# Four-layer graph network over sparse neighbour lists, with a dense fallback

A Trainium2 kernel in raw Bass, and a series of changes to it. Each change is traced through the code, then its result is given.

The 3327 nodes are handled as 26 tiles of 128 rows, the last with 127. ScalarE turns each adjacency tile into marks, and VectorE finds up to 16 neighbours per row, ranks the rows by neighbour count and builds index lists, so that tile `t` needs only `SLOTS[t]` gathered rows per node. For each of four layers, gpsimd gathers rows of the DRAM table `T[l]` into the 32-slot ring `GB`, VectorE and TensorE combine them, and in the first three ScalarE forms the rows that fill the next table. Row `N` of a table stands in for nodes without neighbours and row `N + 1` for empty list slots. Named semaphores order everything, and a flag computed from the lists sends unsuitable inputs to the `dense` program.

## The inputs

The reference program's inputs, by name, type and shape:

~~~text
x: float32 [3327, 512]
adj: int32 [3327, 3327]
L0_gnn_W_self: float32 [512, 512]
L0_gnn_b_self: float32 [512]
L0_gnn_W_nb: float32 [512, 512]
L0_gnn_b_nb: float32 [512]
L0_gnn_W_comb: float32 [1024, 512]
L0_gnn_b_comb: float32 [512]
L1_gnn_W: float32 [8, 512, 64]
L1_gnn_a: float32 [8, 128]
L2_gnn_W: float32 [4, 128, 128]
L2_gnn_a: float32 [4, 256]
L3_gnn_W: float32 [512, 512]
L3_gnn_a1: float32 [512]
L3_gnn_a2: float32 [512]
~~~

## The kernel

This version passes the check below. Parts that the changes do not touch are left out, as marked.

~~~python
import concourse.bass as bass
from concourse import mybir
from contextlib import ExitStack
N, D, P = 3327, 512, 128
NT = 26
LAST = N - (NT - 1) * P
NEG = -9000000000000000.0
HEADS = [1, 8, 4, 1]
FP32 = mybir.dt.float32
I32 = mybir.dt.int32
BF16 = mybir.dt.bfloat16
FP16 = mybir.dt.float16
U32 = mybir.dt.uint32
ALU = mybir.AluOpType
ACT = mybir.ActivationFunctionType
AX = mybir.AxisListType
NK = 16
LROW = 20
NSEG = 5
SEG = 666
PART = SEG + 8
HALF = 256
ROW = 2 * HALF + 8
WIDE = 2 * HALF + 16
LOW = -1e30
GUESS = float(0x5F3759DF - (1 << 30) - (1 << 22))
TILES_WITH = [26, 25, 21, 16, 11, 7, 4, 2, 1, 1, 1, 1, 1, 1, 1]
SLOTS = [sum(t < n for n in TILES_WITH) for t in range(NT)]
TOTAL = sum(SLOTS)
ORDER = [t for pair in zip([24, 23, 22, 21, 20, 19, 18, 17, 16, 15, 14, 13], [1, 2, 3, 4, 0, 5, 6, 7, 8, 9, 10, 11]) for t in pair] + [12, 25]
FIRST = [sum(SLOTS[t] for t in ORDER[:s]) for s in range(NT + 1)]
NS = 32
class Signals(dict):
    def __init__(self, nc, ctx, prefix):
        super().__init__()
        self.nc, self.ctx, self.prefix = nc, ctx, prefix
    def __missing__(self, name):
        self[name] = self.ctx.enter_context(self.nc.semaphore(self.prefix + name))
        return self[name]
class Steps:
    def __init__(self, e, sem):
        self.e, self.sem, self.n = e, sem, 0
    def __call__(self, instruction):
        instruction.then_inc(self.sem, 1)
        self.n += 1
    def wait(self):
        if self.n:
            self.e.wait_ge(self.sem, self.n)
def rows(t):
    return min(P, N - t * P)
def pieces(t):
    return [(0, P)] if t < NT - 1 else [(0, 112), (112, LAST)]
def places():
    base, before, held, at = {}, {}, [None] * NS, 0
    for l in range(4):
        for s, t in enumerate(ORDER):
            if at + SLOTS[t] > NS:
                at = 0
            base[l, s] = at
            for k in range(SLOTS[t]):
                before[l, s, k] = held[at]
                held[at] = (l, s, k)
                at += 1
    return base, before
def dense(nc, ctx, g, dr):
    f, WE, st, ident = g["f"], g["WE"], g["small"], g["ident"]
    S = Signals(nc, ctx, "n_")
# ... lines 68 to 70 left out
    WH = f(13312, NT * D).rearrange("p (t o) -> p t o", o=D)
    base = 13312 * 2
    DB, U = f(base, N), f(base + 3328, N)
    ADJ = f(base + 6656, N).bitcast(I32)
    V = f(base + 9984, N)
    PT = f(base + 13312, NT * P).rearrange("p (t i) -> p t i", i=P)
    WDB = f(base + 13312, 4 * P).rearrange("p (k i) -> p k i", i=P)
    assert base + 13312 + NT * P <= g["arena_words"]
    XT, YT, VT, H, HT, BI = (f(base + D * k, D) for k in range(6))
    W = f(base + 3328, 4 * D).rearrange("p (k o) -> p k o", k=4)
# ... lines 81 to 83 left out
    def got(e, name):
        e.wait_ge(S[name], 1)
        e.sem_clear(S[name])
    def step(e, name, instruction):
        instruction.then_inc(S[name], 1)
        e.wait_ge(S[name], 1)
        e.sem_clear(S[name])
    def sync(e):
        def at(i):
            return bass.ds(nc.s_assert_within(i * P - ((i + 7) >> 5), 0, N - P, skip_runtime_bounds_check_because="i < 26"), P)
        def move(dst, src, **how):
            e.dma_start(dst, src, **how).then_inc(S["moved"], 16)
            e.wait_ge(S["moved"], 16)
            e.sem_clear(S["moved"])
# ... lines 98 to 109 left out
        for l in range(4):
            NH, F = HEADS[l], D // HEADS[l]
# ... lines 112 to 148 left out
    def tensor(e):
        def product(w, n):
            for k in range(4):
                last = e.matmul(ps[:, 0:n], HT[:, k * P:(k + 1) * P], w(k), start=k == 0, stop=k == 3)
            return last
        for l in range(4):
            NH, F = HEADS[l], D // HEADS[l]
            if l == 0:
                got(e, "tensor_turn")
                e.matmul(ps, ones[0:1, :], brow[0:1, 0, :], start=True, stop=True).then_inc(S["vector_turn"], 1)
            with e.Fori(0, NT):
                got(e, "tensor_turn")
# ... lines 161 to 188 left out
    def vector(e):
        def v(instruction):
            step(e, "v_step", instruction)
# ... lines 192 to 207 left out
        for l in range(4):
            NH, F = HEADS[l], D // HEADS[l]
# ... lines 210 to 267 left out
    def scalar(e):
        for l in range(4):
# ... lines 270 to 275 left out
            for h in range(HEADS[l] if l else 0):
                with e.Fori(0, NT):
                    got(e, "scalar_turn")
                    e.activation(U, U, ACT.Exp, bias=st[:, 11:12], accum_out=st[:, 10:11]).then_inc(S["vector_turn"], 1)
    def gpsimd(e):
        pass
    return dict(sync=sync, tensor=tensor, vector=vector, scalar=scalar, gpsimd=gpsimd)
def edges(nc, ctx, g, dr):
    f, psum = g["f"], g["psum"]
    ident, WE = g["ident"], g["WE"]
    S = Signals(nc, ctx, "s_")
    at = [0]
    def take(n, shape=None, dt=None):
        v = f(at[0], n)
        at[0] += n
        if dt is not None:
            v = v.bitcast(dt)
        return v if shape is None else v.rearrange(shape[0], **shape[1])
    by_tile = lambda n: ("p (t c) -> p t c", dict(t=NT))
    X = take(NT * D, ("p (t o) -> p t o", dict(o=D)))
    WLF = [take(4 * WIDE) for _ in range(2)]
    W0 = [w[:, 0:4 * D].rearrange("p (k o) -> p k o", k=4) for w in WLF]
    WL = [w.rearrange("p (k a o) -> p k a o", k=4, a=2) for w in WLF]
    R, LR = take(NT * LROW, by_tile(LROW)), take(NT * LROW, by_tile(LROW))
    IDX, IDP, NID = take(NT * NK, by_tile(NK), U32), take(NT * NK, by_tile(NK), U32), take(NT, None, U32)
    EMPTY, SHARE = (take(NT * NK, by_tile(NK)) for _ in range(2))
    SM = take(2 * NT * 8, ("p (a t h) -> p a t h", dict(a=2, h=8)))
    COUNT, DEG, RDEG, CAP = take(NT), take(NT), take(NT), take(NT)
    HS = take(4 * NT, ("p (k t) -> p k t", dict(k=4)))
    B3, ones16 = take(HALF, None, BF16), take(P // 2, None, BF16)
    UPPER = take(P)
    NCL = NK + 1
    CLASS = take(NCL)
    KIND, AHEAD, ONES = take(NCL * NT), take(NCL * NT + 1), take(NCL * NT)
    RANK, RANK8 = take(NT), take(NT * 8, ("p (t c) -> p t c", dict(c=8)))
    RANKI, TILEI, TILEF, ADDR = take(NT, None, I32), take(NT, None, I32), take(NT), take(NT, None, U32)
    PICK, COLUMN, CAND2, tmp16 = take(NSEG * 8, None, U32), take(NSEG * 8), take(NSEG * 8), take(NK)
    START, EIGHT = take(NSEG), take(4, None, FP16)
    ST6, MV = take(NT * 6, ("p (t c) -> p t c", dict(c=6))), take(NT * 2, ("p (t c) -> p t c", dict(c=2)))
    RS, NM, HV, TT = take(NT), take(NT), take(NT), take(NT)
    hsum, mrow, fl, LONE = take(4), take(ROW), take(5), take(NT - 1)
    small = [take(20) for _ in range(2)]
    H = take(D)
    HT = [take(D, ("p (k i) -> p k i", dict(k=4))) for _ in range(2)]
    WO = [take(WIDE) for _ in range(2)]
    VO = take(D)
    ring = at[0]
    GB = take(NS * WIDE, ("p (n o) -> p n o", dict(o=WIDE)))
    after = at[0]
    at[0] = ring
    S1, S2, PA, PB = (take(4 * D, ("p (k o) -> p k o", dict(k=4))) for _ in range(4))
    MARK = [take(NSEG * PART // 2, None, FP16) for _ in range(2)]
    AB = WO[1][:, 0:D]
    assert at[0] <= after
    at[0] = after
    ADJ = [take(NSEG * SEG) for _ in range(2)]
    assert at[0] <= g["arena_words"], at[0]
    at[0] = after
    XV = [take(2 * D) for _ in range(3)]
    E = [take(NK * 8) for _ in range(2)]
    most, rden = take(8), take(8)
    Y = [take(D) for _ in range(2)]
    assert at[0] <= g["arena_words"], at[0]
    p_t, p_small, p_bias = psum[:, 1, :], psum[:, 4, :], psum[:, 3, :]
    p_prep, p_own = [psum[:, 5, :], psum[:, 6, :]], [psum[:, 2, :], psum[:, 3, :]]
    p_before, p_count = psum[:, 0, 0:NCL * NT], psum[:, 7, 0:NCL * NT]
    p_num = [psum[:, 2, :], psum[:, 3, :], psum[:, 0, :]]
    p_wh, p_sc = psum[:, 6:8, 0:HALF + 8], psum[:, 5, 0:16]
# ... lines 344 to 347 left out
    JOBS = [[] for _ in range(NT + 1)]
    for w, job in work:
        spent += w
        JOBS[next(t for t in range(NT + 1) if t == NT or spent <= total * (t + 1) / 34)].append(job)
    JOBS[16].append(("turn", 3))
    BANKS = [("turn", 0), ("mix", 0), ("turn", 1), ("mix", 1), ("turn", 3)]
    GROUPS = [(0, 5), (5, 13), (13, NT)]
    REDUCES = {7: (1, 0), 9: (1, 1), 12: (2, 0), 14: (2, 1), 18: (3, 0), 20: (3, 1)}
    NORMS = {2: 0, 5: 1, 8: 2}
    BASE, BEFORE = places()
    STEP_OF_LAST = ORDER.index(NT - 1)
    SETUP = dict(ident=2, xpad=3, mark=7, eight=8, start=9, id=11, upper=13, mrow=18, ones=19, we=20, ones16=21, classes=22, line=23,
                 sm=24, cap=24 + len(set(SLOTS)))
    def bank(kind, which, k):
        return 4 * BANKS.index((kind, which)) + k
    def wait_pieces(e, name, t, n):
        e.wait_ge(S[name + "_0"], 16 * n)
        if t == NT - 1:
            e.wait_ge(S[name + "_1"], 16)
    def start_pieces(e, name, t, dst, src):
        for q, (a, b) in enumerate(pieces(t)):
            e.dma_start(dst(a, b), src(a, b)).then_inc(S[f"{name}_{q}"], 16)
    def wait_gather(e, l, s):
        e.wait_ge(S[f"gather{s % 8}"], 16 * (l * sum(SLOTS[t] for t in ORDER[s % 8::8]) + sum(SLOTS[t] for t in ORDER[s % 8:s + 1:8])))
    def wait_used(e, l, s, k):
        n = FIRST[s] + k + 1
        if l == 0:
            e.wait_ge(S["added"], n)
        elif l < 3:
            e.wait_ge(S["summed"], (l - 1) * TOTAL + n)
        else:
            e.wait_ge(S["blended"], n)
    def wait_num_read(e, l, s):
        if l < 3:
            e.wait_ge(S["x_new"], l * NT + s + 1)
        else:
            e.wait_ge(S["y"], s + 1)
    def wait_products(e, m):
        if m < NT:
            e.wait_ge(S["own_self"], m + 1)
        else:
            e.wait_ge(S["proj"], m - NT + 1)
    def wait_stored(e, l, s):
        e.wait_ge(S[f"stored{s % 2}"], 16 * (l * NT // 2 + s // 2 + 1))
        if s == STEP_OF_LAST:
            e.wait_ge(S["stored_end"], 16 * (l + 1))
    def halves(v):
        return v.rearrange("p (a o) -> p a o", a=2)
    def sync(e):
        def load_adj(t):
            if t >= 2:
                e.wait_ge(S["mark"], t - 1)
            if t == NT - 1:
                e.wait_ge(S["adjpad"], 1)
            buf = ADJ[t % 2].bitcast(I32)
            start_pieces(e, f"adj{t % 2}", t, lambda a, b: buf[a:b, 0:N], lambda a, b: dr["adj"][t * P + a:t * P + b, :])
        def load_x(k):
            a, b = GROUPS[k]
            b = min(b, NT - 1)
            e.dma_start(X[:, a:b, :], dr["x"][a * P:b * P, :].rearrange("(t p) o -> p t o", p=P)).then_inc(S[f"x{k}"], 16)
            if k == 2:
                e.wait_ge(S["setup"], SETUP["xpad"])
                t = NT - 1
                start_pieces(e, "xc", t, lambda a, b: X[a:b, t, :], lambda a, b: dr["x"][t * P + a:t * P + b, :])
        def keep_x(k):
            a, b = GROUPS[k]
            b = min(b, NT - 1)
            e.wait_ge(S[f"x{k}"], 16)
            e.dma_start(dr["XV"][a * P:b * P, D:2 * D].rearrange("(t p) o -> p t o", p=P), X[:, a:b, :]).then_inc(S["x_kept"], 16)
            if k == 2:
                t = NT - 1
                wait_pieces(e, "xc", t, 1)
                for a, b in pieces(t):
                    e.dma_start(dr["XV"][t * P + a:t * P + b, D:2 * D], X[a:b, t, :]).then_inc(S["x_kept"], 16)
        e.dma_start(g["brow"][0:1, 1, :], dr["b_comb"].rearrange("(a n) -> a n", a=1)).then_inc(S["bcomb"], 16)
        load_adj(0)
        e.dma_start(PA, dr["W_nb"].rearrange("(k p) o -> p k o", p=P)).then_inc(S["pa0"], 16)
        e.dma_start(PB, dr["W_comb"][D:2 * D, :].rearrange("(k p) o -> p k o", p=P)).then_inc(S["pb0"], 16)
        e.dma_start(g["bcol"], dr["b_nb"].rearrange("(k p) -> p k", p=P), allow_slow_non_contiguous=True).then_inc(S["bcol0"], 16)
        load_adj(1)
        load_x(0)
        e.wait_ge(S["setup"], SETUP["mrow"])
        e.dma_start(dr["T"][0][N:N + 1, :], mrow[0:1, :]).then_inc(S["zero"], 16)
        for l, p in enumerate((32, 64, 64, 96)):
            e.dma_start(dr["T"][l][N + 1:N + 2, :], mrow[p:p + 1, :]).then_inc(S["empty_row"], 16)
            if l:
                e.dma_start(dr["T"][l][N:N + 1, :], mrow[0:1, :]).then_inc(S["zero"], 16)
        for t in range(NT + 1):
            if t + 2 < NT:
                load_adj(t + 2)
            if t in (1, 3):
                load_x((t + 1) // 2)
            if t in (6, 7, 8):
                keep_x(t - 6)
            for job in JOBS[t]:
                if job[0] == "own" and job[3]:
# ... lines 444 to 452 left out
        for l in range(4):
# ... lines 454 to 471 left out
            if l < 2:
                e.wait_ge(S["mrow"], l + 1)
                e.dma_start(dr["T"][l + 1][N:N + 1, :], mrow[0:1, :]).then_inc(S["mean_out"], 16)
            elif l == 2:
                e.wait_ge(S["hsum"], 3)
                e.dma_start(dr["T"][3][N, 0:D].rearrange("(k p) -> p k", p=P), hsum, allow_slow_non_contiguous=True).then_inc(S["mean_out"], 16)
                e.dma_start(dr["T"][3][N:N + 1, D:ROW], mrow[0:1, HALF:HALF + 8]).then_inc(S["mean_out"], 16)
        for k in range(5):
            e.wait_ge(S[f"pw{k}"], 16)
        e.wait_ge(S["pb_out"], 16)
        e.wait_ge(S["out"], 16 * NT)
    def tensor(e):
        def prep_bank(n, fn):
            if n >= 2:
                e.wait_ge(S["bank_out"], n - 1)
            for c in range(3):
                fn(p_prep[n % 2], c)
            fn(p_prep[n % 2], 3).then_inc(S["bank_in"], 1)
        def turn(which):
            src = S2 if which == 3 else PA
            e.wait_ge(S["w3" if which == 3 else f"pa{which}"], 16)
            e.wait_ge(S["setup"], SETUP["ident"])
            for k in range(4):
                prep_bank(bank("turn", which, k),
                          lambda to, c: e.transpose(to[:, c * P:(c + 1) * P], src[:, c, k * P:(k + 1) * P], ident))
        def mix(which, k):
            w = (PB, S2)[which]
            e.wait_ge(S["bank_out"], bank("turn", which, 3) + 1)
            e.wait_ge(S[f"pb{which}"], 16)
            prep_bank(bank("mix", which, k),
                      lambda to, c: e.matmul(to, S1[:, c, k * P:(k + 1) * P], w[:, c, :], start=c == 0, stop=c == 3))
        def bias(which):
            w = (PB, S2)[which]
            e.wait_ge(S[f"bcol{which}"], 16)
            e.wait_ge(S[f"pb{which}"], 16)
            for c in range(4):
                last = e.matmul(p_bias[0:1, :], g["bcol"][:, c:c + 1], w[:, c, :], start=which == 0 and c == 0, stop=False)
            last.then_inc(S["bias_mm"], 1)
            if which:
                e.wait_ge(S["bcomb"], 16)
                e.wait_ge(S["setup"], SETUP["ones"])
                e.matmul(p_bias[0:1, :], g["ones"][0:1, 0:1], g["brow"][0:1, 1, :], start=False, stop=True).then_inc(S["bias_sum"], 1)
        def turn_rows(src, n, m):
            if m:
                e.wait_ge(S["ht"], m)
            for k in range(4):
                last = e.transpose(p_t[:, k * P:k * P + n], src[0:n, k * P:(k + 1) * P], ident[0:n, 0:n])
            last.then_inc(S["tr"], 1)
        def node_tr(t, m, src=None):
            e.wait_ge(S["h"], m + 1)
            turn_rows(H if src is None else src, rows(t), m)
        def own(t, which, part):
            n = rows(t)
            if t == 0 and which == part == 0:
                node_tr(0, 0)
            if part == 0:
                e.wait_ge(S["ht"], t + 1)
                e.wait_ge(S["bank_out"], bank("mix", which, 3) + 1)
                if which:
                    e.wait_ge(S["b3"], 3 * 16)
                    e.wait_ge(S["setup"], SETUP["ones16"])
                elif t == 0:
                    e.wait_ge(S["bias_row"], 1)
                if t:
                    e.wait_ge(S[("own_row", "v_row")[which]], t)
            for k in (2 * part, 2 * part + 1):
                last = e.matmul(p_own[which][0:n, :], HT[t % 2][:, k, 0:n], W0[which][:, k, :], start=k == 0, stop=k == 3 and which == 0)
            if part and which == 0:
                last.then_inc(S["own_nb"], 1)
            if part and which:
                e.matmul(p_own[1][0:n, :], ones16[0:3, 0:n], B3[0:3, :], start=False, stop=True).then_inc(S["own_self"], 1)
            if (which, part) == (0, 0) and t + 1 < NT:
                node_tr(t + 1, t + 1)
        def do(job):
            if job[0] == "turn":
                turn(job[1])
            elif job[0] == "mix":
                mix(job[1], job[2])
            elif job[0] == "bias":
                bias(job[1])
            else:
                own(job[1], job[2], job[3])
# ... lines 554 to 556 left out
        e.wait_ge(S["kinds"], 1)
        e.wait_ge(S["setup"], SETUP["upper"])
        e.matmul(p_before, UPPER, KIND, start=True, stop=True)
        e.matmul(p_count, g["ones"], KIND, start=True, stop=True).then_inc(S["counts"], 1)
        for job in JOBS[NT]:
            do(job)
        def products(l, s, k):
            t, m = ORDER[s], (l + 1) * NT + s
            n, ht = rows(t), HT[m % 2]
            if k == 0:
                e.wait_ge(S["ht"], m + 1)
                if s == 0:
                    e.wait_ge(S[f"wl{l}"], 32)
                    e.wait_ge(S["we"], 2)
                if m == NT:
                    e.wait_ge(S["ranked"], 1)
# ... lines 573 to 578 left out
        def scores_of(s):
            t, m = ORDER[s], 3 * NT + s
            n = rows(t)
            e.wait_ge(S["ht"], m + 1)
            e.wait_ge(S["scored_row"], m - NT)
            for k in range(4):
                last = e.matmul(p_sc[0:n, :], HT[m % 2][:, k, 0:n], WE[:, 2, k, :], start=k == 0, stop=k == 3)
            last.then_inc(S["proj"], 1)
        def sums(l, s, k):
# ... lines 588 to 595 left out
            e.matmul(p_num[s % 3].rearrange("p (a o) -> p a o", a=2), ident, halves(GB[:, BASE[l, s] + k, :])[:, :, 0:HALF],
                     start=k == 0, stop=k == SLOTS[ORDER[s]] - 1).then_inc(S["summed"], 1)
        def mean(l):
            e.wait_ge(S["hsum"], l + 1)
            for a in range(2):
                for k in range(4):
                    last = e.matmul(p_t[0:1, a * HALF:(a + 1) * HALF], hsum[:, k:k + 1], WL[l][:, k, a, 0:HALF], start=k == 0, stop=k == 3)
            last.then_inc(S["mean"], 1)
            e.wait_ge(S["mrow"], l + 1)
        for r in range(2, NT + 2):
            node_tr(ORDER[r - 2], NT + r - 2)
            for k in range(4):
                products(0, r - 2, k)
        e.wait_ge(S["fl"], 1)
        e.matmul(p_small[:, 0:1], g["ones"], fl[:, 4:5], start=True, stop=True).then_inc(S["flag_mm"], 1)
        mean(0)
        for l in (1, 2):
            for r in range(1, NT + 4):
                if 0 <= r - 4 < NT:
                    node_tr(ORDER[r - 4], (l + 1) * NT + r - 4, None if l == 1 else WO[(r - 4) % 2])
                n = SLOTS[ORDER[r - 1]] if r - 1 < NT else 0
                for k in range(max(n, 4)):
                    if k < n:
                        sums(l, r - 1, k)
                    if l == 1 and k < 4 and 0 <= r - 4 < NT:
                        products(l, r - 4, k)
                if l == 2 and 0 <= r - 4 < NT:
                    scores_of(r - 4)
            if l == 1:
                mean(1)
        for s, t in enumerate(ORDER):
            m, n = 4 * NT + s, rows(t)
            e.wait_ge(S["blended"], FIRST[s + 1])
            turn_rows(Y[s % 2], n, m)
            e.wait_ge(S["ht"], m + 1)
            if s == 0:
                e.wait_ge(S["w_end"], 16)
            if s >= 3:
                wait_num_read(e, 3, s - 3)
            else:
                wait_num_read(e, 2, NT - 1)
            for k in range(4):
                last = e.matmul(p_num[s % 3][0:n, :], HT[m % 2][:, k, 0:n], W0[0][:, k, :], start=k == 0, stop=k == 3)
            last.then_inc(S["proj"], 1)
    def scalar(e):
        def turn(which):
            if which == 1:
                e.wait_ge(S["bank_in"], bank("mix", 0, 3) + 1)
            if which == 3:
                e.wait_ge(S["pw3"], 16)
                e.wait_ge(S["scored"], 4)
            for k in range(4):
                n = bank("turn", which, k)
                e.wait_ge(S["bank_in"], n + 1)
                e.activation(S1[:, k, :], p_prep[n % 2], ACT.Copy).then_inc(S["bank_out"], 1)
        def mix(which, k):
            n = bank("mix", which, k)
            e.wait_ge(S["bank_in"], n + 1)
            e.activation(W0[which][:, k, :], p_prep[n % 2], ACT.Copy).then_inc(S["bank_out"], 1)
        def bias(which):
            if which:
                e.wait_ge(S["bias_sum"], 1)
                e.activation(g["brow"][0:1, 0, :], p_bias[0:1, :], ACT.Copy).then_inc(S["bias_row"], 1)
        def node_h(to, t, m, scale, shift):
            n = rows(t)
            if m:
                e.wait_ge(S["tr"], m)
            e.activation(to[0:n, 0:D], X[0:n, t, :], ACT.Relu, bias=shift[0:n, :], scale=scale[0:n, :]).then_inc(S["h"], 1)
        def first_h(t):
            e.wait_ge(S["ln0"], [a <= t < b for a, b in GROUPS].index(True) + 1)
            node_h(H, t, t, RS[:, t:t + 1], NM[:, t:t + 1])
        def node_ht(t, m, summed=True):
            n = rows(t)
            ht = HT[m % 2]
            e.wait_ge(S["tr"], m + 1)
            if m >= 2:
                wait_products(e, m - 2)
            if not summed:
                e.activation(ht[:, :, 0:n], p_t.rearrange("p (k i) -> p k i", k=4)[:, :, 0:n], ACT.Copy).then_inc(S["ht"], 1)
                return
            for k in range(4):
                last = e.activation(ht[:, k, 0:n], p_t[:, k * P:k * P + n], ACT.Copy, accum_out=HS[:, k, t:t + 1])
            last.then_inc(S["ht"], 1)
        def own(t, which, part):
            n = rows(t)
            if t == 0 and which == part == 0:
                first_h(0)
                node_ht(0, 0, False)
                first_h(1)
            if part and which == 0:
                e.wait_ge(S["own_nb"], t + 1)
                if t:
                    wait_pieces(e, "tout", t - 1, t)
                e.activation(WO[0][0:n, 0:D], p_own[0][0:n, :], ACT.Copy).then_inc(S["own_row"], 1)
            if part and which:
                e.wait_ge(S["own_self"], t + 1)
                if t:
                    wait_pieces(e, "vout", t - 1, t)
                e.activation(VO[0:n, :], p_own[1][0:n, :], ACT.Copy).then_inc(S["v_row"], 1)
            if (which, part) == (0, 0) and t + 1 < NT:
                node_ht(t + 1, t + 1, False)
                if t + 2 < NT:
                    first_h(t + 2)
        def mark(t):
            wait_pieces(e, f"adj{t % 2}", t, t // 2 + 1)
            if t >= 2:
                e.wait_ge(S["scan"], t - 1)
            else:
                e.wait_ge(S["setup"], SETUP["mark"])
            e.activation(MARK[t % 2].rearrange("p (s n) -> p s n", s=NSEG)[:, :, 0:SEG], ADJ[t % 2].bitcast(I32).rearrange("p (s n) -> p s n", s=NSEG),
                         ACT.Sign, accum_out=COUNT[:, t:t + 1]).then_inc(S["mark"], 1)
        mark(0)
        for t in range(NT + 1):
            if t + 1 < NT:
                mark(t + 1)
            for job in JOBS[t]:
                if job[0] == "turn":
# ... lines 713 to 719 left out
        def exp(l, s):
            j, w = (l - 1) * NT + s, SLOTS[ORDER[s]] * HEADS[l]
            e.wait_ge(S["shifted"], j + 1)
            e.activation(E[j % 2][:, 0:w], E[j % 2][:, 0:w], ACT.Exp).then_inc(S["exp"], 1)
        def wait_row_free(l, s):
            if s >= 2:
                wait_stored(e, l, s - 2)
            elif l:
                wait_stored(e, l - 1, NT - 2 + s)
            else:
                wait_pieces(e, "tout", NT - 1, NT)
        def products_out(l, s):
            t = ORDER[s]
            n, buf = rows(t), WO[s % 2]
            wait_products(e, (l + 1) * NT + s)
            wait_row_free(l, s)
            e.activation(halves(buf)[0:n, :, :], p_wh[0:n, :, :], ACT.Copy).then_inc(S["row"], 1)
            e.activation(SM[0:n, (l + 1) % 2, t, :], p_wh[0:n, 1, HALF:HALF + 8], ACT.Copy).then_inc(S["scored_row"], 1)
        def scores_out(s):
            t = ORDER[s]
            n = rows(t)
            wait_products(e, 3 * NT + s)
            e.activation(SM[0:n, 1, t, :], p_sc[0:n, 8:16], ACT.Copy)
            e.activation(WO[s % 2][0:n, D:ROW], p_sc[0:n, 0:8], ACT.Copy).then_inc(S["scored_row"], 1)
        def new_h(l, s):
            m = (l + 1) * NT + s
            e.wait_ge(S["ln"], l * NT + s + 1)
            if l == 2:
                wait_row_free(l, s)
            node_h(WO[s % 2] if l == 2 else H, ORDER[s], m, small[m % 2][:, 8:9], small[m % 2][:, 9:10])
        def elu(s):
            e.wait_ge(S["summed"], TOTAL + FIRST[s + 1])
            if s >= 2:
                e.wait_ge(S["x_new"], 2 * NT + s - 1)
            e.activation(Y[s % 2], p_num[s % 3], ACT.Relu, scale=-1.0).then_inc(S["below"], 1)
            e.wait_ge(S["below"], s + 1)
            e.activation(Y[s % 2], Y[s % 2], ACT.Exp, scale=-1.0).then_inc(S["elu"], 1)
        def mean_row(l):
            e.wait_ge(S["mean"], l + 1)
            if l:
                e.wait_ge(S["mean_out"], 16)
            else:
                e.wait_ge(S["zero"], 4 * 16)
            for a in range(2):
                last = e.activation(mrow[0:1, a * (HALF + 8):a * (HALF + 8) + HALF], p_t[0:1, a * HALF:(a + 1) * HALF], ACT.Copy)
            last.then_inc(S["mrow"], 1)
        wait_products(e, NT - 1)
        for l in range(2):
            for a in range(2):
                last = e.activation(WL[l][:, :, a, HALF:HALF + 8], WE[:, l, :, 8 * a:8 * a + 8], ACT.Copy)
            last.then_inc(S["we"], 1)
        for r in range(1, NT + 4):
            if 0 <= r - 3 < NT:
# ... lines 773 to 800 left out
    def gpsimd(e):
        setup = Steps(e, S["setup"])
        def memset(to, value):
            setup.wait()
            setup(e.memset(to, value))
        def identity_in(to, op):
            memset(to, 0.0 if op == ALU.not_equal else 1.0)
            fill, pattern, mult = (1.0, [[-1, P]], 1) if op == ALU.not_equal else (0.0, [[1, P]], -1)
            setup.wait()
            setup(e.affine_select(out=to, in_=to, compare_op=op, fill=fill, base=0, pattern=pattern, channel_multiplier=mult))
        def iota(to, pattern, base, mult):
            setup.wait()
            setup(e.iota(to, pattern=pattern, base=base, channel_multiplier=mult, allow_small_or_imprecise_dtypes=True))
        identity_in(ident, ALU.not_equal)
        memset(X[96:P, NT - 1, :], 0.0)
        for m in range(2):
            memset(MARK[m], 1.0)
            memset(ADJ[m][:, N:], 0.0)
        memset(EIGHT, 1.0)
        iota(START, [[SEG, NSEG]], 1, 0)
        memset(R.rearrange("p t c -> p (t c)"), 0.0)
        iota(R[:, :, 17], [[P, NT]], 0, 1)
        identity_in(UPPER, ALU.is_gt)
        memset(mrow, 0.0)
        memset(mrow[0:1, D:ROW], float(N))
        memset(mrow[32:33, D:ROW], float(N + 1))
        memset(mrow[64:65, HALF:HALF + 8], LOW)
        memset(mrow[96:97, D:ROW], LOW)
        memset(g["ones"], 1.0)
        memset(WE.rearrange("p l k h -> p (l k h)"), 0.0)
        memset(ones16, 1.0)
        iota(CLASS, [[-1, NCL]], NK, 0)
        memset(ONES, 1.0)
        memset(SM.rearrange("p a t h -> p (a t h)"), 0.0)
        for n in sorted(set(SLOTS), reverse=True):
            memset(CAP[:, SLOTS.index(n):], float(n))
        assert setup.n == SETUP["cap"]
        e.wait_ge(S["bank_in"], bank("turn", 0, 3) + 1)
        e.dma_start(PA, dr["W_self"].rearrange("(k p) o -> p k o", p=P)).then_inc(S["pa1"], 16)
# ... lines 840 to 856 left out
        def keep(which):
            src = W0[which] if which < 2 else S1
            e.dma_start(dr["PW"][which], src.rearrange("p k o -> p (k o)")).then_inc(S[f"pw{which}"], 16)
        def score_weights(l, s):
            NH, F = HEADS[l], D // HEADS[l]
# ... lines 862 to 910 left out
        score_weights(3, 1)
        e.wait_ge(S["mark"], NT - 2)
        e.memset(ADJ[(NT - 1) % 2][96:P, :], 0.0).then_inc(S["adjpad"], 1)
        e.wait_ge(S["ranked"], 1)
        for t in range(NT):
            e.indirect_dma_start(dr["LIST"], bass.IndirectOffsetOnAxis(ap=ADDR[:, t:t + 1], axis=0), R[:, t, :], None,
                                 bounds_check=NT * P - 1, oob_is_err=False).then_inc(S["listed"], 16)
        for t0, t1, n in ((0, NT - 1, P), (NT - 1, NT, LAST)):
            e.dma_start(dr["T"][0][t0 * P:t0 * P + (t1 - t0 - 1) * P + n, D:ROW].rearrange("(t p) c -> p t c", p=n),
                        RANK8[0:n, t0:t1, :]).then_inc(S["places"], 16)
        def rows_of(l, s):
            t = ORDER[s]
            if s >= 8:
                wait_used(e, l, s - 8, SLOTS[ORDER[s - 8]] - 1)
            for k in range(SLOTS[t]):
                old = BEFORE[l, s, k]
                if old is not None:
                    wait_used(e, *old)
                e.indirect_dma_start(GB[:, BASE[l, s] + k, 0:ROW], None, dr["T"][l],
                                     bass.IndirectOffsetOnAxis(ap=(IDP if l else IDX)[:, t, k:k + 1], axis=0)).then_inc(S[f"gather{s % 8}"], 16)
        e.wait_ge(S["scan"], NT)
        e.wait_ge(S["reduced"], 6)
        e.wait_ge(S["pw4"], 16)
        e.wait_ge(S["scored"], 6)
        wait_pieces(e, "tout", NT - 1, NT)
        wait_pieces(e, "vout", NT - 1, NT)
        e.wait_ge(S["x_kept"], 16 * 5)
        e.wait_ge(S["zero"], 4 * 16)
        e.wait_ge(S["empty_row"], 4 * 16)
        e.wait_ge(S["places"], 32)
        e.wait_ge(S["idx"], 1)
        for s, t in enumerate(ORDER):
            rows_of(0, s)
            if s >= 3:
                e.wait_ge(S["x_new"], s - 2)
            e.indirect_dma_start(XV[s % 3], None, dr["XV"], bass.IndirectOffsetOnAxis(ap=NID[:, t:t + 1], axis=0),
                                 bounds_check=N - 1, oob_is_err=False).then_inc(S[f"xv{s % 3}"], 16)
# ... lines 948 to 963 left out
    def vector(e):
# ... lines 965 to 1011 left out
        def reduce(l, s):
            NH, F = HEADS[l], D // HEADS[l]
            e.wait_ge(S["scored"], 2 * (l - 1) + s + 1)
            e.tensor_reduce(WE[:, l - 1, :, 8 - 8 * s:8 - 8 * s + NH], S2.rearrange("p k (h o) -> p k h o", o=F),
                            AX.X, ALU.add).then_inc(S["reduced"], 1)
        def go(work, n=1):
            for _ in range(n):
                next(work, None)
        none = iter(())
        for t in range(NT):
# ... lines 1022 to 1027 left out
            order.wait()
            e.wait_ge(S["mark"], t + 1)
            if t == 0:
                e.wait_ge(S["setup"], SETUP["id"])
            for s in range(NSEG):
                picked = e.max_index(PICK[:, s * 8:s * 8 + 8], EIGHT, MARK[t % 2][:, s * PART:(s + 1) * PART])
                if s == NSEG - 1:
                    picked.then_inc(S["scan"], 1)
                go(nrm, n_norm)
            if t in REDUCES:
                reduce(*REDUCES[t])
            r, found = R[:, t, 0:NK], R[:, t, NK:NK + 1]
            pick, column = (v.rearrange("p (s k) -> p s k", k=8) for v in (PICK, COLUMN))
            e.wait_ge(S["scan"], t + 1)
            scan_step(e.tensor_tensor(column, pick, START.unsqueeze(2).broadcast_to([P, NSEG, 8]), ALU.add))
            go(nrm, 2 * n_norm)
            scan_step.wait()
            scan_step(e.scalar_tensor_tensor(COLUMN, PICK, float(SEG), COLUMN, ALU.is_lt, ALU.mult))
            go(nrm, 2 * n_norm)
            scan_step.wait()
            scan_step(e.max(r[:, 0:8], COLUMN))
            go(nrm, n_norm)
            scan_step.wait()
            scan_step(e.match_replace(CAND2, r[:, 0:8], COLUMN, 0.0))
            go(nrm, 40)
            scan_step.wait()
            scan_step(e.max(r[:, 8:16], CAND2))
            scan_step.wait()
            scan_step(e.tensor_scalar(tmp16, r, 0.0, 0.0, ALU.is_gt, ALU.add, accum_out=found))
            scan_step.wait()
            scan_step(e.tensor_scalar(tmp16[:, 0:1], found, 0.0, float(N + 1), ALU.is_equal, ALU.mult))
            scan_step.wait()
            order(e.tensor_tensor(r[:, 0:1], r[:, 0:1], tmp16[:, 0:1], ALU.add))
        place = Steps(e, S["place_step"])
        kind = KIND.rearrange("p (c t) -> p c t", t=NT)
        scan_step.wait()
        order.wait()
        e.wait_ge(S["setup"], SETUP["cap"])
        place(e.memset(AHEAD[:, 0:1], 0.0))
        e.tensor_tensor(kind, CLASS.unsqueeze(2).broadcast_to([P, NCL, NT]), R[:, :, NK].unsqueeze(1).broadcast_to([P, NCL, NT]),
                        ALU.is_equal).then_inc(S["kinds"], 1)
        e.wait_ge(S["counts"], 1)
        place(e.tensor_tensor_scan(AHEAD[:, 1:], ONES, p_count, 0.0, ALU.mult, ALU.add))
        place.wait()
        ahead = AHEAD[:, 0:NCL * NT]
        place(e.tensor_tensor(ahead, ahead, p_before, ALU.add))
        place.wait()
# ... lines 1075 to 1082 left out
        place.wait()
        place(e.tensor_scalar(TILEF, TILEI, float(1 - NT * P), None, ALU.mult))
        place.wait()
        e.scalar_tensor_tensor(ADDR, RANK, float(NT), TILEF, ALU.mult, ALU.add).then_inc(S["ranked"], 1)
        e.wait_ge(S["lists_in"], 16)
        lists = LR[:, :, 0:NK]
        place(e.tensor_scalar(EMPTY, lists, 0.0, float(N + 2), ALU.is_equal, ALU.mult))
        place(e.tensor_copy(NID, LR[:, :, 17]))
        place(e.tensor_scalar(DEG, LR[:, :, NK], 1.0, None, ALU.max))
        place.wait()
        e.scalar_tensor_tensor(IDX, lists, -1.0, EMPTY, ALU.add, ALU.add).then_inc(S["idx"], 1)
        place(e.reciprocal(RDEG, DEG))
        place.wait()
        place(e.scalar_tensor_tensor(SHARE, lists, 0.0, RDEG.unsqueeze(2).broadcast_to([P, NT, NK]), ALU.not_equal, ALU.mult))
        place(e.tensor_scalar(LONE, LR[:, 0:NT - 1, 0], float(N + 1), None, ALU.is_equal))
        place(e.tensor_tensor(CAP, LR[:, :, NK], CAP, ALU.subtract))
        place.wait()
        place(e.tensor_tensor(COUNT, COUNT, R[:, :, NK], ALU.not_equal))
        place.wait()
        place(e.tensor_reduce(fl[:, 0:1], COUNT, AX.X, ALU.max))
        place(e.tensor_reduce(fl[:, 1:2], R[:, :, NK - 1], AX.X, ALU.max))
        place(e.tensor_reduce(fl[:, 2:3], CAP, AX.X, ALU.max))
        place(e.tensor_reduce(fl[:, 3:4], LONE, AX.X, ALU.max))
        place.wait()
        e.tensor_reduce(fl[:, 4:5], fl[:, 0:4], AX.X, ALU.max).then_inc(S["fl"], 1)
        ln, added, soft, blend = (Steps(e, S[n]) for n in ("ln_step", "added", "soft_step", "blended"))
        def norm(l, s):
# ... lines 1110 to 1121 left out
        def mean_h(l):
            e.wait_ge(S["ht"], (l + 2) * NT)
            if l:
                e.wait_ge(S["mean"], l)
            place(e.tensor_reduce(hsum, HS, AX.X, ALU.add))
            place.wait()
            e.tensor_scalar(hsum, hsum, 1.0 / N, None, ALU.mult).then_inc(S["hsum"], 1)
        for r in range(NT + 1):
            nrm = norm(0, r - 1) if r else none
            if r < NT:
                t, base, y, xv = ORDER[r], BASE[0, r], Y[r % 2], XV[r % 3]
                wait_gather(e, 0, r)
                e.tensor_copy(IDP[:, t, 0:SLOTS[t]], GB[:, base:base + SLOTS[t], D]).then_inc(S["moved"], 1)
                go(nrm)
                e.wait_ge(S[f"xv{r % 3}"], 16 * (r // 3 + 1))
# ... lines 1137 to 1141 left out
                added.wait()
                e.scalar_tensor_tensor(X[:, t, :], y, 0.0, xv[:, D:2 * D], ALU.max, ALU.add).then_inc(S["x_new"], 1)
            go(nrm, 12)
        mean_h(0)
        e.wait_ge(S["flag_mm"], 1)
        e.tensor_scalar(g["flag"], p_small[:, 0:1], 0.5, None, ALU.is_gt).then_inc(S["flag"], 1)
        def weights_of(l, s):
            j, n, NH = (l - 1) * NT + s, SLOTS[ORDER[s]], HEADS[l]
            return j, n, NH, E[j % 2][:, 0:n * NH].rearrange("p (k h) -> p k h", h=NH)
# ... lines 1151 to 1182 left out
        def weigh(l, s, k):
            j, n, NH, u = weights_of(l, s)
            both = halves(GB[:, BASE[l, s] + k, :])[:, :, 0:HALF].rearrange("p a (h o) -> p a h o", o=D // NH)
            p = u[:, k, :].rearrange("p (a h) -> p a h", a=2).unsqueeze(3).broadcast_to([P, 2, NH // 2, D // NH])
            e.wait_ge(S["normalized"], j + 1)
            e.tensor_tensor(both, both, p, ALU.mult).then_inc(S["weighed"], 1)
# ... lines 1189 to 1256 left out
_W = {"W_self": "L0_gnn_W_self", "b_self": "L0_gnn_b_self", "W_nb": "L0_gnn_W_nb", "b_nb": "L0_gnn_b_nb",
      "W_comb": "L0_gnn_W_comb", "b_comb": "L0_gnn_b_comb", "W1": "L1_gnn_W", "a1": "L1_gnn_a",
      "W2": "L2_gnn_W", "a2": "L2_gnn_a", "W3": "L3_gnn_W", "a30": "L3_gnn_a1", "a31": "L3_gnn_a2"}
def program(nc, ins, out):
    dr = {k: ins[v] for k, v in _W.items()}
    dr.update(x=ins["x"], adj=ins["adj"], out=out)
    with ExitStack() as ctx:
        def scratch(name, shape):
            return nc.dram_tensor(name, shape, FP32, kind="Internal").ap()
# ... lines 1266 to 1277 left out
        arena = ctx.enter_context(nc.sbuf_tensor("arena", [P, words], FP32))
        misc = ctx.enter_context(nc.sbuf_tensor("misc", [P, 1536], FP32))
        flag = ctx.enter_context(nc.sbuf_tensor("flag", [P, 1], I32))
        psum = ctx.enter_context(nc.psum_tensor("psum", [P, 8, D], FP32))
        def f(o, n):
            return arena[:, o:o + n]
# ... lines 1284 to 1288 left out
        def run(name, programs):
            with nc.Block(name) as block:
                block.sync(programs["sync"])
                block.tensor(programs["tensor"])
                block.vector(programs["vector"])
                block.scalar(programs["scalar"])
                block.gpsimd(programs["gpsimd"])
# ... lines 1296 to 1298 left out
        def fallback(program):
            def emit(e):
                full = e.value_load(g["flag"][0:1, 0:1], min_val=0, max_val=1)
                with e.If(full == 1):
                    program(e)
            return emit
        run("dense", {name: fallback(program) for name, program in general.items()})
_INS = ["x", "adj", *_W.values()]
def kernel(**inputs):
# ... lines 1308 to 1313 left out
    for name in _INS:
        a = _np.ascontiguousarray(inputs[name])
        arrays[f"in_{name}"] = a
        args[name] = nc.dram_tensor(f"in_{name}", a.shape, _mybir.dt.from_np(a.dtype), kind="ExternalInput").ap()
    out = nc.dram_tensor("out_0", (N, D), _mybir.dt.float32, kind="ExternalOutput").ap()
# ... lines 1319 to 1322 left out
~~~

## The check

Each version is built for the chip and then run in the instruction-level simulator with its race detector on. The run must end, and the outputs must be finite and agree with the reference within bounds. A version can fail by a data race (a PSUM bank conflict among them), a semaphore race, a deadlock, NaN or inf, wrong values, a read of memory that it has not written, or a refusal by the build. The simulator fills memory that was never written with NaN and refuses most reads of bytes that still belong to an earlier tile.

## Change 1, to the kernel above

~~~diff
--- before.py
+++ after.py
@@ -300,7 +300,7 @@
     IDX, IDP, NID = take(NT * NK, by_tile(NK), U32), take(NT * NK, by_tile(NK), U32), take(NT, None, U32)
     EMPTY, SHARE = (take(NT * NK, by_tile(NK)) for _ in range(2))
     SM = take(2 * NT * 8, ("p (a t h) -> p a t h", dict(a=2, h=8)))
-    COUNT, DEG, RDEG, CAP = take(NT), take(NT), take(NT), take(NT)
+    FOUND, COUNT, DEG, RDEG, CAP = take(NT), take(NT), take(NT), take(NT), take(NT)
     HS = take(4 * NT, ("p (k t) -> p k t", dict(k=4)))
     B3, ones16 = take(HALF, None, BF16), take(P // 2, None, BF16)
     UPPER = take(P)
@@ -430,8 +430,6 @@
         e.dma_start(dr["T"][0][N:N + 1, :], mrow[0:1, :]).then_inc(S["zero"], 16)
         for l, p in enumerate((32, 64, 64, 96)):
             e.dma_start(dr["T"][l][N + 1:N + 2, :], mrow[p:p + 1, :]).then_inc(S["empty_row"], 16)
-            if l:
-                e.dma_start(dr["T"][l][N:N + 1, :], mrow[0:1, :]).then_inc(S["zero"], 16)
         for t in range(NT + 1):
             if t + 2 < NT:
                 load_adj(t + 2)
@@ -759,7 +757,7 @@
             if l:
                 e.wait_ge(S["mean_out"], 16)
             else:
-                e.wait_ge(S["zero"], 4 * 16)
+                e.wait_ge(S["zero"], 16)
             for a in range(2):
                 last = e.activation(mrow[0:1, a * (HALF + 8):a * (HALF + 8) + HALF], p_t[0:1, a * HALF:(a + 1) * HALF], ACT.Copy)
             last.then_inc(S["mrow"], 1)
@@ -935,7 +933,7 @@
         wait_pieces(e, "tout", NT - 1, NT)
         wait_pieces(e, "vout", NT - 1, NT)
         e.wait_ge(S["x_kept"], 16 * 5)
-        e.wait_ge(S["zero"], 4 * 16)
+        e.wait_ge(S["zero"], 16)
         e.wait_ge(S["empty_row"], 4 * 16)
         e.wait_ge(S["places"], 32)
         e.wait_ge(S["idx"], 1)
~~~

The change adds an unused take FOUND, drops the early writes of mrow[0:1, :] to row N of T[1] to T[3], and lowers two waits on zero to 16. Two things are to be checked: whether row N of each of these tables is fully written through mean_out before any gather reads it, and whether 16 on zero shows that every transfer counted there has landed.

`mrow` is `ROW` = 520 words wide. For `l` of 0 and 1, sync waits `S["mrow"]` at `l + 1` and copies all of `mrow[0:1, :]` to row `N` of `T[l + 1]`. For `l == 2` one transfer fills `0:D` from `hsum`, 4 × 128 = 512 words, and another fills the 8 words of `D:ROW`. Every word of the three rows is therefore written through `mean_out`. The kernel it starts from overwrites the same rows with the same transfers and passes the race detector. sync issues each of them after `HS` of the layer that fills the table has been summed. A gather ordered ahead of one would hand a node without neighbours the early row in place of the mean, but in layers 1 to 3 gpsimd waits for `mean_out` before it gathers for tile `NT - 1`, which holds all such nodes in inputs that the flag accepts. Any gather that touches row `N` already stands behind them.

Only the transfer to `T[0]` still counts on `zero`. The Trainium skill's page "DMA: Bandwidth & Descriptors" says that the full 16 of a transfer means its data has landed. Both lowered waits ask for exactly that: gpsimd sees row `N` of `T[0]` in place, and `mean_row(0)` overwrites `mrow[0:1]` after its only earlier reader. `FOUND` has no user.

Verdict: it passes the check.

Result: the version passed the check.

## Change 2, to the kernel above

~~~diff
--- before.py
+++ after.py
@@ -627,7 +627,7 @@
             m, n = 4 * NT + s, rows(t)
             e.wait_ge(S["blended"], FIRST[s + 1])
             turn_rows(Y[s % 2], n, m)
-            e.wait_ge(S["ht"], m + 1)
+            e.wait_ge(S["ht"], 4 * (m + 1))
             if s == 0:
                 e.wait_ge(S["w_end"], 16)
             if s >= 3:
@@ -671,11 +671,10 @@
             if m >= 2:
                 wait_products(e, m - 2)
             if not summed:
-                e.activation(ht[:, :, 0:n], p_t.rearrange("p (k i) -> p k i", k=4)[:, :, 0:n], ACT.Copy).then_inc(S["ht"], 1)
+                e.activation(ht[:, :, 0:n], p_t.rearrange("p (k i) -> p k i", k=4)[:, :, 0:n], ACT.Copy).then_inc(S["ht"], 4)
                 return
             for k in range(4):
-                last = e.activation(ht[:, k, 0:n], p_t[:, k * P:k * P + n], ACT.Copy, accum_out=HS[:, k, t:t + 1])
-            last.then_inc(S["ht"], 1)
+                e.activation(ht[:, k, 0:n], p_t[:, k * P:k * P + n], ACT.Copy, accum_out=HS[:, k, t:t + 1]).then_inc(S["ht"], 1)
         def own(t, which, part):
             n = rows(t)
             if t == 0 and which == part == 0:
~~~

The change makes node_ht raise ht by four per tile, one per activation where sums are kept, and scales the wait in tensor's last loop. Two things are to be checked: whether every wait on ht in turn_rows, own, products and scores_of shows its tile's copies from p_t to HT finished, and whether the wait in mean_h shows all of HS written.

A copy without sums now adds 4 to `ht` at once, and the four summing copies add 1 each, so tile `m` is finished only at `4 * (m + 1)`. The waits in `turn_rows` (`m`), `own` (`t + 1`), `products` and `scores_of` (`m + 1`) keep their numbers. In the `own` phase every step is 4, so the wait for 26 at `t` = 25 is met at 28 or more. TensorE then issues `node_tr(ORDER[0], NT)` and `products(0, 0, 0)`, whose wait for `m + 1` = 27 is already met.

Those products read `HT[26 % 2]`, which is `HT[0]`. ScalarE refills `HT[0]` in `node_ht` after `tr` reaches 27 and `own_self` reaches 25, both raised by TensorE instructions ahead of the products. Nothing orders the refill against the products' reads, on the chip as well: a data race on `HT[0]`.

`mean_h(0)` waits for 2 × 26 = 52, while the `own` phase alone gives 104, so it shows no column of `HS` written. That second fault comes later, after VectorE's layer-0 loop.

Verdict: it fails with a data race.

Result: the version failed with a data race.

~~~text
RaceCondition: Single-core race (core 0)
WRITE(arena) without proper synchronization with prior op READ(arena) which is PE instruction #435, but this WRITE is only synchronized with PE instructions through #433.
Prior Instruction I-1174 :  PE Matmult out=[dt.float32@psum_set+3584:[[4096, 128], [1, 264]]] in=[dt.float32@arena_set+13576:[[51160, 128], [1, 264]], dt.float32@arena_set+24583:[[51160, 128], [1, 128]]] start_tensor_calc=True stop_tensor_calc=False tile_size=(128, 128) tile_position=(0, 0) 
Current Instruction I-8677 : ACT Activation wait:S[s_own_self]>=25 out=[dt.float32@arena_set+24583:[[51160, 128], [1, 128]], dt.float32@arena_set+20810:[[51160, 128], [1, 1]]] in=[dt.float32@psum_set+512:[[4096, 128], [1, 128]], 0, 1, 0] func=ActivationFunctionType.Copy  update:S[s_ht]++1
~~~

## Change 3, to the kernel above

~~~diff
--- before.py
+++ after.py
@@ -935,7 +935,7 @@
         wait_pieces(e, "tout", NT - 1, NT)
         wait_pieces(e, "vout", NT - 1, NT)
         e.wait_ge(S["x_kept"], 16 * 5)
-        e.wait_ge(S["zero"], 4 * 16)
+        e.wait_ge(S["zero"], 16)
         e.wait_ge(S["empty_row"], 4 * 16)
         e.wait_ge(S["places"], 32)
         e.wait_ge(S["idx"], 1)
~~~

The change lowers gpsimd's wait on zero before the first gathers from 4 * 16 to 16, while sync still issues four transfers on that semaphore. Two things are to be checked: whether 16 on zero shows that row N of T[0] has landed before rows_of(0, s) reads it, and whether the other three writes are ordered before the mean_out writes and later gathers of their rows.

sync issues one copy of `mrow[0:1, :]` to row `N` of `T[0]` and three more to `T[1]`, `T[2]` and `T[3]`, each with `.then_inc(S["zero"], 16)` and with no wait between them, so `zero` climbs to 64. By the Trainium skill's page "DMA: Bandwidth & Descriptors", a transfer's engines post their increments separately, and transfers in flight on one semaphore can fill each other's count. A value of 16 can be reached by increments of the later copies while part of the `T[0]` row is still to land. The wait on `empty_row` stands behind the wait on `zero` in gpsimd's program and does not change which increments can meet that one. `rows_of(0, s)` reads that row wherever `IDX` is `N`, which is a node with no neighbour. gpsimd's wait on `zero` thus names no particular transfer, which is a semaphore race.

`mean_row(0)` still waits for `4 * 16` before it raises `mrow`, and sync sends the first `mean_out` transfer after that, with those for `T[2]` and `T[3]` later in its program. The three early writes are ordered before them, so the failure lies in gpsimd's wait alone.

Verdict: it fails with a semaphore race.

Result: the version failed with a semaphore race.

~~~text
SemaphoreRace: Pool (I-10310) waits for semaphore $108 s_zero >= 16, which can be met by SP (I-59) (incremented it to 16) and also by SP (I-66) (incremented it to 64): on hardware the wait may pass after either.
~~~
